# Moving part of the one-hot key construction from the Vector engine to the Scalar engine

A Trainium2 kernel in raw Bass, reviewed for correctness before it was run.

## The reference

~~~python
import numpy as np
import jax
import jax.numpy as jnp
def _softmax(x, axis=-1):
    return jax.nn.softmax(x, axis=axis)
def _gelu(x):
    return jax.nn.gelu(x, approximate=True)
def _silu(x):
    return jax.nn.silu(x)
def _sigmoid(x):
    return jax.nn.sigmoid(x)
def _layernorm(x, axis=-1, eps=1e-05):
    m = jnp.mean(x, axis=axis, keepdims=True)
    v = jnp.var(x, axis=axis, keepdims=True)
    return (x - m) / jnp.sqrt(v + eps)
def _scatter_add(tgt, idx, src, axis=0):
    return tgt.at[idx].add(src)
def _segment_sum(src, seg, n):
    return jax.ops.segment_sum(src, seg, n)
kernel_name = 'mk_gnn_resnorm_d1_gnn_r8_f7e9a5'
def setup_inputs(seed: int=0):
    np.random.seed(seed)
    _w = jnp.asarray
    def _rec_inputs():
        import jax
        import jax.numpy as jnp
        _gk = jax.random.key(seed)
        x = -0.000202 + 1 * jax.random.normal(jax.random.fold_in(_gk, 1), (12500, 64), jnp.float32)
        src = jax.random.randint(jax.random.fold_in(_gk, 2), (400000,), 0, 12500, jnp.int32)
        dst = jax.random.randint(jax.random.fold_in(_gk, 3), (400000,), 0, 12500, jnp.int32)
        _o = jnp.argsort(dst, stable=True)
        src = src[_o]
        dst = dst[_o]
        edge_attr_64 = -8.16379e-05 + 0.999858 * jax.random.normal(jax.random.fold_in(_gk, 12), (400000, 64), jnp.float32)
        edge_weight1 = jax.random.uniform(jax.random.fold_in(_gk, 13), (400000, 1), jnp.float32, 0.0, 0.999999)
        return (x, src, dst, edge_attr_64, edge_weight1)
    x, src, dst, edge_attr_64, edge_weight1 = _rec_inputs()
    def _L0_gnn_setup():
        import jax, jax.numpy as jnp
        import numpy as np
        N_SRC = 12500
        N_DST = 12500
        N_EDGES = 200000
        HID = 64
        key = jax.random.key(seed)
        ks = jax.random.split(key, 7)
        feat_src = jax.random.normal(ks[0], (N_SRC, HID), dtype=jnp.float32)
        review_feat = jax.random.normal(ks[1], (N_EDGES, HID), dtype=jnp.float32)
        edge_w = jax.random.uniform(ks[2], (N_EDGES, 1), dtype=jnp.float32)
        bound = float(np.sqrt(6.0 / (HID + HID)))
        node_w = jax.random.uniform(ks[3], (HID, HID), dtype=jnp.float32, minval=-bound, maxval=bound)
        review_w = jax.random.uniform(ks[4], (HID, HID), dtype=jnp.float32, minval=-bound, maxval=bound)
        src_idx = jax.random.randint(ks[5], (N_EDGES,), 0, N_SRC, dtype=jnp.int32)
        dst_idx = jax.random.randint(ks[6], (N_EDGES,), 0, N_DST, dtype=jnp.int32)
        return {'feat_src': feat_src, 'review_feat': review_feat, 'edge_w': edge_w, 'node_w': node_w, 'review_w': review_w, 'src_idx': src_idx, 'dst_idx': dst_idx}
    _L0_gnn_all = _L0_gnn_setup()
    _L0_gnn_in = {k: v for k, v in _L0_gnn_all.items() if k in ('node_w', 'review_w')}
    del _L0_gnn_all
    return {'x': x, 'src': src, 'dst': dst, 'edge_attr_64': edge_attr_64, 'edge_weight1': edge_weight1, 'L0_gnn_node_w': _L0_gnn_in['node_w'], 'L0_gnn_review_w': _L0_gnn_in['review_w']}
def reference(x, src, dst, edge_attr_64, edge_weight1, L0_gnn_node_w, L0_gnn_review_w):
    import jax
    import jax.numpy as jnp
    def _L0_gnn_ref(feat_src, review_feat, edge_w, node_w, review_w, src_idx, dst_idx):
        import jax, jax.numpy as jnp
        import numpy as np
        N_SRC = 12500
        N_DST = 12500
        N_EDGES = 200000
        HID = 64
        h = feat_src @ node_w.T
        rf = review_feat @ review_w.T
        m = (h[src_idx] + rf) * edge_w
        return jax.ops.segment_sum(m, dst_idx, num_segments=N_DST)
    x = _layernorm(x + _L0_gnn_ref(x, edge_attr_64, edge_weight1, L0_gnn_node_w, L0_gnn_review_w, src, dst), axis=-1)
    return x
_drawn_inputs = setup_inputs
def setup_inputs(seed=0):
    import zlib
    import numpy as np
    out = dict(_drawn_inputs(seed))
    spreads = {}
    factors = {}
    for name, (base, spread) in spreads.items():
        noise = np.random.default_rng([zlib.crc32(name.encode()), seed]).standard_normal(out[name].shape)
        drawn = base * np.exp(spread * noise) if base else spread * noise
        out[name] = jnp.asarray(drawn.astype(out[name].dtype))
    for name, factor in factors.items():
        out[name] = (out[name] * factor).astype(out[name].dtype)
    return out
~~~

## The kernel before

This version passed the check below.

Parts that the change does not touch are left out, as marked.

~~~python
from collections import namedtuple
from contextlib import ExitStack
import concourse.bass as bass
from concourse import mybir
ALU = mybir.AluOpType
ACT = mybir.ActivationFunctionType
F32 = mybir.dt.float32
F16 = mybir.dt.float16
BF16 = mybir.dt.bfloat16
F32R = mybir.dt.float32r
I32 = mybir.dt.int32
I16 = mybir.dt.int16
U32 = mybir.dt.uint32
AX_X = mybir.AxisListType.X
P = 128
LO_BITS = 7
TILES = 25
CHUNK_SLOTS = 2
PARTS = 5
PART_BUFS = 3
WIN = 128
WIN_SHIFT = 7
W_HIGH = -(1 << 12)
SPAN = 7
UT = 16
PAD = 32
SUB = 8
FAR = -1000.0
LN_EPS = 1e-5
D = 3
GW = 21
RG = 6
ROUNDS = 20
GATHERED = 4
SUMMED = 6
SPILLS = 8
HOT_BUFS = 6
ATTR_BUFS = 2
NOWHERE = 1000.0
PORTIONS_AT = (4, 8, 12, 16, 20)
SUM_G, MULTIPLY_G, SUM_A, MULTIPLY_A, TURN = 4, 8, 12, 16, 8
def build(nc, x, src, dst, attr, weight, node_w, review_w, out):
    NODES, F = x.shape
    EDGES = src.shape[0]
    CHUNK = P * TILES
    ALL_CHUNKS = EDGES // CHUNK
    PER_PART = TILES // PARTS
    UNIT = UT * P
    HI = (NODES - 1) // P + 1
    QUADS = P // PAD
    STACK = UT // QUADS
    KEYS = HI * D
    NS = GW * D
    EVACS = GW // 2 + 1
    RW = RG * GW
    FIRST_NODE = NODES - ROUNDS * RW * D
    G_UNITS = ROUNDS * GATHERED
    FROM = G_UNITS * UNIT
    A_UNITS = (EDGES - FROM - 1) // UNIT + 1
    A_FROM = EDGES - A_UNITS * UNIT
    A_EXTRA = (FROM - A_FROM) // P
    SAMPLES = A_UNITS * UT
    ROW0 = A_FROM // P
    G_LANES, A_LANES = GATHERED * UT, SUMMED * UT
    LANES = max(G_LANES, A_LANES)
    BATCH = max(GATHERED, SUMMED)
    LAST_A = A_UNITS - (ROUNDS - 1) * SUMMED
    CELLS = 4
    SPILL_NS = SPILLS * D
    assert STACK * SUB == PAD and SPAN <= SUB
    assert EDGES == ALL_CHUNKS * CHUNK and 2 * F == P and EDGES % P == 0
    assert TILES == PARTS * PER_PART and WIN == 1 << WIN_SHIFT and P == 1 << LO_BITS
    assert GW % 2 == 1 and RG % 2 == 0 and RW % HOT_BUFS == 0 and RW <= P and CELLS * RW <= 512
    assert ROUNDS % 2 == 0 and ROUNDS >= 4 and KEYS % 2 == 0 and KEYS <= 512
    assert 0 < LAST_A <= SUMMED and G_UNITS <= P and A_UNITS <= P and SAMPLES % 4 == 0 and SAMPLES // 4 <= 512
    assert 0 <= A_EXTRA < UT and FIRST_NODE >= 0 and SPILLS % 2 == 0 and SPILLS <= GW
    MAX_WINDOWS = (NODES - 1) // WIN + 1
    ALL_WINDOWS = MAX_WINDOWS * ALL_CHUNKS
    J = 8
    edges = [*range(0, HI, J), HI]
    blocks = [(h, until - h) for h, until in zip(edges, edges[1:])]
    BLOCKS = len(blocks)
    ACT_BLOCKS = BLOCKS // 2 + 1
    BY_P = NODES // P
    with ExitStack() as ctx:
        def sb(name, shape, dt=F32):
            return ctx.enter_context(nc.sbuf_tensor(name, shape, dt))
        def ps(name, shape, dt=F32):
            return ctx.enter_context(nc.psum_tensor(name, shape, dt))
        def sem(name):
            return ctx.enter_context(nc.semaphore(name))
# ... lines 92 to 110 left out
        quad_of = sb("quad_of", [LANES, P])
        all_ones = sb("all_ones", [P, P])
        part_i = sb("part_i", [P, 2], I32)
        part_f = sb("part_f", [P, 3])
# ... lines 115 to 122 left out
        a_slot_hot = sb("a_slot_hot", [P, WIN])
        g_slots = sb("g_slots", [P, 2 * F])
        a_slots = sb("a_slots", [P, F])
        sample_tab = sb("sample_tab", [P, SAMPLES], I16)
        compared = sb("compared", [RW, SAMPLES], BF16)
        b_all = sb("b_all", [RW, ROUNDS])
        bias_all = sb("bias_all", [RW, ROUNDS])
        start_all = sb("start_all", [RW, ROUNDS])
        over_all = sb("over_all", [RW, ROUNDS])
        less = sb("less", [RW, 4])
        row_i = sb("row_i", [RW, 1], I32)
        run_i = sb("run_i", [RW, 1], I32)
        dst_row = sb("dst_row", [RW, P], I32)
        run_src = sb("run_src", [RW, P], I32)
        run_dst = sb("run_dst", [RW, P], I32)
        run_w = sb("run_w", [RW, P])
        off = sb("off", [RW, P])
        off2 = sb("off2", [RW, P])
        KEY, LO, W_LOW, W_TOP = range(CELLS)
        packed = sb("packed", [P, CELLS, P])
        cols = [sb(f"cols{b}", [P, CELLS, RW]) for b in range(2)]
        hot_key = [sb(f"hot_key{b}", [P, KEYS], F32R) for b in range(HOT_BUFS)]
        hot_lo = [sb(f"hot_lo{b}", [P, 2, P], F32R) for b in range(HOT_BUFS)]
        tri = sb("tri", [RW, RW])
        rank = sb("rank", [RW, 2, ROUNDS])
        chosen = sb("chosen", [RW, SPILLS, ROUNDS])
        taken = sb("taken", [RW, SPILLS, ROUNDS])
        spill_of = sb("spill_of", [RW, 2, SPILLS])
        lane_bad = sb("lane_bad", [RW, 1])
        spill_b = sb("spill_b", [SPILLS, 2])
        spill_i = sb("spill_i", [SPILLS, 1], I32)
        spill_tab = sb("spill_tab", [1, SPILLS], I32)
        bad_tab = sb("bad_tab", [1, 4])
        column = sb("column", [P, WIN])
        count16 = sb("count16", [P, KEYS], F16)
        ident = sb("ident", [P, P])
        eps = sb("eps", [P, 1])
        g_tab = sb("g_tab", [1, G_UNITS], I32)
        a_tab = sb("a_tab", [1, A_UNITS], I32)
        flag_tab = sb("flag_tab", [1, 1], I32)
        ok_tab = sb("ok_tab", [1, 1], I32)
        w_t = sb("w_t", [2 * F, 2 * F])
        w_mean = sb("w_mean", [2 * F, 1])
        x_total = packed[:, 0, 0:HI]
        room = counts[:, :, :, :].rearrange("p b h n -> p (b h n)")
        ROOM = 2 * HI * NS
        def part(at, np_, shape, dt=F32):
# ... lines 170 to 172 left out
            flat = room[0:np_, at:at + size]
            flat = flat.bitcast(dt) if dt != F32 else flat
            return at + size, flat.rearrange("p (a b) -> p a b", a=shape[0])
        at, u_dst = part(0, G_UNITS, [UT, P], I32)
        at, u_lo_hi = part(at, G_UNITS, [2, UT])
# ... lines 178 to 256 left out
        run_ready = sem("run_ready")
        runs_landed = sem("runs_landed")
        prep_step = sem("prep_step")
        prepared = sem("prepared")
        turned = sem("turned")
        cols_ready = sem("cols_ready")
        gathered = [sem(f"gathered{s}") for s in range(GATHERED)]
        g_attr_landed = [sem(f"g_attr_landed{s}") for s in range(ATTR_BUFS)]
        a_attr_landed = [sem(f"a_attr_landed{s}") for s in range(ATTR_BUFS)]
        g_hot_made = sem("g_hot_made")
        a_hot_made = sem("a_hot_made")
        g_slot_hot_made = sem("g_slot_hot_made")
        a_slot_hot_made = sem("a_slot_hot_made")
        g_summed = sem("g_summed")
        a_summed = sem("a_summed")
        g_copied = sem("g_copied")
        a_copied = sem("a_copied")
        g_multiplied = sem("g_multiplied")
        a_multiplied = sem("a_multiplied")
        added = sem("added")
        hot_ready = sem("hot_ready")
        counted = sem("counted")
        counts_read = sem("counts_read")
        x_summed = sem("x_summed")
        x_added = sem("x_added")
        spill_step = sem("spill_step")
        spill_totals = sem("spill_totals")
        spill_ranked = sem("spill_ranked")
        spill_chosen = sem("spill_chosen")
        spill_found = sem("spill_found")
        spill_ready = sem("spill_ready")
        spill_landed = sem("spill_landed")
        spill_checked = sem("spill_checked")
        spill_bad = sem("spill_bad")
        ok_ready = sem("ok_ready")
        gathers_begun = sem("gathers_begun")
        general_go = sem("general_go")
        general_done = sem("general_done")
        chunk_dst_loaded = sem("chunk_dst_loaded")
        chunk_cols = sem("chunk_cols")
        chunk_turned = sem("chunk_turned")
        chunk_tables = sem("chunk_tables")
        src_landed = [sem(f"src_landed{s}") for s in range(CHUNK_SLOTS)]
# ... lines 300 to 320 left out
        def by_partition(dram, c):
            return dram[bass.ds(c * CHUNK, CHUNK)].rearrange("(p k) -> p k", k=TILES)
        weights = weight.rearrange("e a -> (e a)")
        def is_narrow(eng):
            return eng.value_load(flag_tab[0:1, 0:1], min_val=0, max_val=1)
        def is_ok(eng):
            eng.wait_ge(ok_ready, 1)
            return eng.value_load(ok_tab[0:1, 0:1], min_val=0, max_val=1)
        Round = namedtuple("Round", "r p")
        def first(at, g):
            return at.r * RW + g * GW
        def evacs_before(at, g):
            return at.r * (RG * EVACS) + g * EVACS
        def group_no(at, g):
            return at.r * RG + g
        def windows_of(at, g):
            return SPILLS if isinstance(at.r, int) and at.r == ROUNDS - 1 and g == RG else GW
        def a_units(at):
            return LAST_A if isinstance(at.r, int) and at.r == ROUNDS - 1 else SUMMED
        PER_ROUND = GATHERED + SUMMED + 2 * RG
        BEGUN_ADDS = 3
# ... lines 342 to 447 left out
        def _(pool):
# ... lines 449 to 462 left out
            def gather_row(q):
# ... lines 464 to 468 left out
                ).then_inc(row_landed, 16)
            def gather_runs_to(tiles, index, landed):
                for tile, dram in zip(tiles, (src, dst, weights)):
                    pool.indirect_dma_start(
# ... lines 473 to 561 left out
        def _(dve):
# ... lines 563 to 591 left out
            def take_src(q, p):
                dve.wait_ge(g_read, q + 1)
                dve.tensor_copy(g_src_cols[p][:, :], g_turn_ps[:, 0:G_LANES]).then_inc(src_ready, 1)
            def make_hot_of(hot_tile, cols_tile, i, made, n):
                hot = hot_tile[:, :, 0:QUADS * PAD].rearrange("p q (j c) -> p q j c", j=QUADS)[:, :, :, 0:SPAN]
                shape = [P, STACK, QUADS, SPAN]
                rel, w = (cols_tile[:, n_, i * UT:(i + 1) * UT].rearrange("p (q j) -> p q j", q=STACK)
                          .unsqueeze(3).to_broadcast(shape) for n_ in range(2))
                number = column[:, 0:SPAN].unsqueeze(1).unsqueeze(1).to_broadcast(shape)
                dve.tensor_tensor(hot, number, rel, ALU.is_equal).then_inc(made, 1)
                dve.wait_ge(made, n * 2 + 1)
                dve.tensor_tensor(hot, hot, w, ALU.mult).then_inc(made, 1)
            def make_g_hot(at, i):
                u = at.r * GATHERED + i
# ... lines 606 to 630 left out
            def add_a(at, i):
                u = at.r * SUMMED + i
                base = dve.value_load(a_tab[0:1, bass.ds(u, 1)], min_val=0, max_val=NODES - 1)
                dve.wait_ge(added, adds_before(at, i) + (1 if i < GATHERED else 0))
                dve.wait_ge(a_multiplied, u + 2)
                dve.tensor_tensor(sums[F:2 * F, bass.ds(base, WIN)], sums[F:2 * F, bass.ds(base, WIN)], a_window_ps,
                                  ALU.add).then_inc(added, 1)
            def add_x(at, g):
# ... lines 639 to 641 left out
                for half in range(2):
                    dve.wait_ge(added, before + half)
                    made = dve.tensor_tensor(to, to, x_ps[half * F:(half + 1) * F, 0:NS], ALU.add)
                    made.then_inc(added, 1)
            def add_spills():
                before = adds_before(Round(ROUNDS - 1, 1), RG)
                dve.wait_ge(x_summed, ROUNDS * RG + 2)
                for s in range(SPILLS):
                    node = dve.value_load(spill_tab[0:1, s:s + 1], min_val=0, max_val=NODES - 1)
                    to = sums[0:F, bass.ds(node, D)]
                    for half in range(2):
                        dve.wait_ge(added, before + 2 * s + half)
                        dve.tensor_tensor(to, to, x_ps[half * F:(half + 1) * F, s * D:(s + 1) * D], ALU.add
                                          ).then_inc(added, 1)
                dve.wait_ge(added, before + 2 * SPILLS)
            def find_rows(q):
                half = 0.5 * SAMPLES - 1.0 + ROW0
# ... lines 659 to 673 left out
            def prepare_runs(n, b, before):
# ... lines 675 to 677 left out
                dve.tensor_scalar(t, dst_i, b, 1.0, ALU.subtract, ALU.subtract)
                dve.tensor_scalar(pack_i[:, KEY, :], src_i, LO_BITS, None, ALU.arith_shift_right)
                dve.tensor_scalar(pack_i[:, LO, :], src_i, P - 1, None, ALU.bitwise_and)
                dve.tensor_scalar(pack_i[:, W_TOP, :], w_i.bitcast(I32), W_HIGH, None, ALU.bitwise_and
# ... lines 682 to 685 left out
                dve.tensor_tensor(pack[:, W_LOW, :], w_i, pack[:, W_TOP, :], ALU.subtract)
                dve.scalar_tensor_tensor(pack[:, KEY, :], pack_i[:, KEY, :], float(D), t, ALU.mult, ALU.add
                                         ).then_inc(prep_step, 1)
                dve.wait_ge(prep_step, before + 2)
                dve.tensor_scalar(far, far, 1.5, NOWHERE, ALU.is_gt, ALU.mult).then_inc(prep_step, 1)
                dve.wait_ge(prep_step, before + 4)
                dve.scalar_tensor_tensor(pack[:, KEY, :], pack[:, KEY, :], 1.0, far, ALU.add, ALU.add
                                         ).then_inc(prepared, 1)
            def prepare(q):
                dve.wait_ge(runs_landed, (q + 1) * 48)
                if not isinstance(q, int) or q >= 1:
                    dve.wait_ge(turned, q)
                over = over_all[:, bass.ds(q, 1)]
                prepare_runs(RW, b_all[:, bass.ds(q, 1)], q * 5)
                dve.tensor_scalar(over, off[:, P - 1:P], 1.5, None, ALU.is_lt).then_inc(prep_step, 1)
                dve.wait_ge(prep_step, q * 5 + 5)
                dve.scalar_tensor_tensor(over, start_all[:, bass.ds(q, 1)], float(EDGES - P), over,
                                         ALU.is_lt, ALU.mult)
            def make_hot(at, g, k):
                h, j = (g * GW + k) % HOT_BUFS, (g % RG) * GW + k
                cols_ = cols[at.p if g < RG else 1 - at.p]
                n = first(at, g) + k
                if k == 0 and g % RG == 0:
                    dve.wait_ge(cols_ready, at.r + g // RG + 1)
                if not isinstance(n, int) or n >= HOT_BUFS:
                    dve.wait_ge(counted, n - HOT_BUFS + 1)
                dve.tensor_scalar(hot_key[h][:, :], count16[:, :], cols_[:, KEY, j:j + 1], None, ALU.is_equal)
                dve.scalar_tensor_tensor(
                    hot_lo[h][:, :, :], count16[:, 0:P].unsqueeze(1).to_broadcast([P, 2, P]), cols_[:, LO, j:j + 1],
                    cols_[:, W_LOW:W_TOP + 1, j].unsqueeze(2).to_broadcast([P, 2, P]), ALU.is_equal, ALU.mult
                ).then_inc(hot_ready, 1)
            spill_steps = 0
            def spill_did(ins):
                nonlocal spill_steps
                spill_steps += 1
                ins.then_inc(spill_step, 1)
                dve.wait_ge(spill_step, spill_steps)
            def total_spills():
                spill_did(dve.tensor_scalar(chosen[:, 0, :], start_all[:, :], float(EDGES - 2 * P), None, ALU.is_gt))
                dve.tensor_tensor_scan(rank[:, 0, :], all_ones[0:RW, 0:ROUNDS], over_all[:, :], 0.0, ALU.mult, ALU.add)
                spill_did(dve.tensor_tensor(chosen[:, 0, :], chosen[:, 0, :], over_all[:, :], ALU.mult))
                dve.tensor_reduce(lane_bad[:, :], chosen[:, 0, :], AX_X, ALU.add)
                dve.tensor_tensor(rank[:, 1, :], rank[:, 0, :], over_all[:, :], ALU.subtract).then_inc(spill_totals, 1)
            def choose_spills():
                dve.wait_ge(spill_ranked, 1)
                shape = [RW, SPILLS, ROUNDS]
                spill_did(dve.tensor_scalar(rank[:, 1, :], rank[:, 1, :], turn_ps[0:RW, 0:1], None, ALU.add))
                dve.tensor_scalar(bad_tab[:, 0:1], turn_ps[0:1, 1:2], float(SPILLS), None, ALU.is_gt)
                spill_did(dve.tensor_tensor(chosen[:, :, :], rank[:, 1, :].unsqueeze(1).to_broadcast(shape),
                                            column[0:RW, 0:SPILLS].unsqueeze(2).to_broadcast(shape), ALU.is_equal))
                spill_did(dve.tensor_tensor(chosen[:, :, :], chosen[:, :, :],
                                            over_all[:, :].unsqueeze(1).to_broadcast(shape), ALU.mult))
# ... lines 738 to 747 left out
            def find_spills():
                dve.wait_ge(spill_found, 1)
                dve.tensor_scalar(spill_b[:, 0:1], turn_ps[0:SPILLS, 1:2], -NOWHERE, None, ALU.add)
                dve.tensor_scalar(spill_tab[:, :], turn_ps[0:1, 2:2 + SPILLS], -NOWHERE, 0.0, ALU.add, ALU.max)
                dve.tensor_scalar(bad_tab[:, 1:2], turn_ps[0:1, 2 + SPILLS:3 + SPILLS], 0.0, None, ALU.is_gt)
                dve.tensor_scalar(spill_i[:, :], turn_ps[0:SPILLS, 0:1], float(P), float(EDGES - P), ALU.add, ALU.min
                                  ).then_inc(spill_ready, 1)
            def prepare_spills():
                dve.wait_ge(spill_landed, 48)
                prepare_runs(SPILLS, spill_b[:, 0:1], ROUNDS * 5)
                dve.tensor_scalar(spill_b[:, 1:2], off[0:SPILLS, P - 1:P], 1.5, None, ALU.is_lt).then_inc(spill_checked, 1)
            def judge_spills():
                dve.wait_ge(spill_bad, 1)
                spill_did(dve.tensor_scalar(bad_tab[:, 2:3], turn_ps[0:1, 0:1], 1.0, None, ALU.mult))
                spill_did(dve.tensor_reduce(bad_tab[:, 3:4], bad_tab[:, 0:3], AX_X, ALU.add))
                dve.tensor_scalar(ok_tab[:, :], bad_tab[:, 3:4], 0.0, None, ALU.is_equal).then_inc(ok_ready, 1)
            def add_chunk(c, s, r, first=None):
                base = dve.value_load(base_tab[0:1, 0, bass.ds(c, 1)], min_val=0, max_val=NODES - 1)
                if first is None:
                    first = dve.value_load(window_tab[0:1, 0, bass.ds(c, 1)], min_val=0, max_val=ALL_WINDOWS)
                until = dve.value_load(window_tab[0:1, 0, bass.ds(c + 1, 1)], min_val=0, max_val=ALL_WINDOWS)
                dve.wait_ge(edge_landed[s], (r + 1) * 48)
                dve.wait_ge(left_ready, first + c + 1)
                dve.tensor_scalar(dst_left[:, 0, :], dst_sb[:, s, :], lo_all[:, 0, bass.ds(c, 1)], None, ALU.subtract
                                  ).then_inc(left_ready, 1)
                with dve.Fori(first, until) as w:
                    dve.wait_ge(left_ready, w + c + 2)
                    for q in range(PARTS):
                        if q >= PART_BUFS:
                            dve.wait_ge(part_used[q - PART_BUFS], w + 1)
                        for i in range(PER_PART):
                            k = q * PER_PART + i
                            made = dve.tensor_scalar(scatter[:, q % PART_BUFS, i * WIN:(i + 1) * WIN], column[:, :],
                                                     dst_left[:, 0, k:k + 1], w_sb[:, s, k:k + 1],
                                                     ALU.is_equal, ALU.mult)
                        made.then_inc(scatter_ready[q], 1)
                    dve.wait_ge(window_summed, w + 1)
                    dve.wait_ge(window_added, w + 1)
# ... lines 786 to 817 left out
            def total_nodes():
                dve.wait_ge(x_tab_loaded, 32 if NODES % P else 16)
                for h0, j in blocks:
                    made = dve.tensor_reduce(x_total[:, h0:h0 + j], x_tab[:, h0:h0 + j, :], AX_X, ALU.add)
                made.then_inc(totals_ready, 1)
                dve.wait_ge(totals_ready, 1)
            def centre(b):
# ... lines 825 to 914 left out
            step(dve.tensor_reduce(worst[:, 0, 3:4], worst[:, 0, 0:3], AX_X, ALU.max))
            dve.tensor_scalar(flag_tab[:, 0:1], worst[:, 0, 3:4], 0.0, None, ALU.is_equal).then_inc(tables_ready, 1)
            dve.wait_ge(w_turned, 1)
            step(dve.tensor_reduce(w_mean[:, :], w_t_ps[:, 0:F], AX_X, ALU.add))
            step(dve.tensor_scalar(w_mean[:, :], w_mean[:, :], 1.0 / F, None, ALU.mult))
            for a in range(2):
                made = dve.tensor_scalar(w_t[:, a * F:(a + 1) * F], w_t_ps[:, 0:F], w_mean[:, 0:1], None, ALU.subtract)
            made.then_inc(w_t_ready, 1)
            dve.wait_ge(tables_ready, 1)
            narrow = is_narrow(dve)
            with dve.If(narrow == 1):
# ... lines 926 to 935 left out
                def step_of(at, g):
# ... lines 937 to 951 left out
                    for k in range(HOT_BUFS, GW + HOT_BUFS):
# ... lines 953 to 973 left out
                        if k == 24 and has_a:
                            add_a(at, g)
                            if later_a:
                                make_a_slot_hot(*next_unit(at, g, SUMMED))
                        if k < GW and k < windows_of(at, c):
                            make_hot(at, c, k)
                        elif k >= GW and not (last and c == RG):
                            make_hot(at, c + 1, k - GW)
                    add_x(at, g)
                def round_of(at):
                    for g in range(RG):
                        step_of(at, g)
                each_round(dve, round_of)
# ... lines 987 to 994 left out
                dve.memset(sums[:, :], 0.0).then_inc(general_go, 1)
                dve.wait_ge(general_go, 1)
                make_chunk_tables()
                until = each_chunk(dve, add_chunk)
                dve.wait_ge(window_added, until + 1)
                dve.sem_inc(general_done, 1)
            dve.sem_inc(sums_ready, 1)
            finish()
        @block.scalar
        def _(act):
            def read_g(q, p):
                act.wait_ge(g_turned, q + 1)
                act.activation(g_slot_dst[p][:, :], g_first_ps, ACT.Identity, bias=part_f[:, 1:2])
                act.activation(g_cols[p][:, :, :].rearrange("p n t -> p (n t)"), g_turn_ps[:, G_LANES:3 * G_LANES],
                               ACT.Copy).then_inc(g_read, 1)
            def read_a(q, p):
                act.wait_ge(a_turned, q + 1)
                act.activation(a_slot_dst[p][:, :], a_first_ps, ACT.Identity, bias=part_f[:, 1:2])
                act.activation(a_cols[p][:, :, :].rearrange("p n t -> p (n t)"), a_turn_ps, ACT.Copy).then_inc(a_read, 1)
            def read_cols(q, p, n=RW):
                act.wait_ge(turned, q + 1)
                act.activation(cols[p][:, :, 0:n], turn_ps[:, 0:CELLS * n].rearrange("p (q t) -> p q t", q=CELLS), ACT.Copy
                               ).then_inc(cols_ready, 1)
            def compare(q):
                if not isinstance(q, int) or q >= 1:
                    act.wait_ge(row_ready, q)
                act.activation(compared[:, :], sample_tab[0:RW, :], ACT.Sign, bias=bias_all[:, bass.ds(q, 1)],
                               accum_out=less[:, 0:1]).then_inc(compared_all, 1)
            def copy_g(at, i):
                u = at.r * GATHERED + i
                act.wait_ge(g_summed, u + 1 + GATHERED)
                act.wait_ge(g_multiplied, u + 1)
                act.activation(g_slots[:, :], g_slots_ps, ACT.Copy).then_inc(g_copied, 1)
            def copy_a(at, i):
                u = at.r * SUMMED + i
                act.wait_ge(a_summed, u + 1 + ATTR_BUFS)
                act.wait_ge(a_multiplied, u + 1)
                act.activation(a_slots[:, :], a_slots_ps, ACT.Copy).then_inc(a_copied, 1)
            def read_counts(at, g, e):
                n = min(2, windows_of(at, g) - 2 * e)
                act.wait_ge(counted, first(at, g) + (2 * e + n))
                no = group_no(at, g)
                if e == 0 and (not isinstance(no, int) or no >= 1):
                    act.wait_ge(x_summed, no)
                to = counts[:, g % 2, :, 2 * e * D:(2 * e + n) * D].rearrange("p h (a d) -> p a h d", d=D)
                act.activation(to, count_ps[(g + e) % 2][:, 0:n, 0:KEYS].rearrange("p a (h d) -> p a h d", d=D), ACT.Copy
                               ).then_inc(counts_read, 1)
            act.wait_ge(consts_ready, 1)
            read_g(0, 0)
            act.wait_ge(samples_spread, 1)
            for h in range(2):
                last = act.activation(sample_tab[:, h * (SAMPLES // 2):(h + 1) * (SAMPLES // 2)]
                                      .rearrange("p (a s) -> p a s", a=2),
                                      count_ps[h][:, :, 0:SAMPLES // 4], ACT.Copy)
            last.then_inc(samples_read, 1)
            act.wait_ge(samples_read, 1)
            compare(0)
            read_a(0, 0)
            act.wait_ge(u_dst_loaded, 16)
            act.dma_start(x_tab[:, 0:BY_P, :], x[0:BY_P * P, :].rearrange("(h l) f -> l h f", l=P)
                          ).then_inc(x_tab_loaded, 16)
            if BY_P < HI:
                act.dma_start(x_tab[0:NODES - BY_P * P, BY_P, :], x[BY_P * P:NODES, :]).then_inc(x_tab_loaded, 16)
            act.wait_ge(tables_ready, 1)
            with act.If(is_narrow(act) == 1):
                read_cols(0, 0)
                for e in range(EVACS):
                    read_counts(Round(0, 0), 0, e)
                def step_of(at, g):
                    last = is_last(at)
                    c = g + 1
                    evacs = (windows_of(at, c) + 1) // 2
                    for e in range(EVACS):
                        if e < evacs:
                            read_counts(at, c, e)
                        if e == 1 and g < GATHERED:
                            copy_g(at, g)
                        if e == 2 and g == 0 and not last:
                            compare(at.r + 1)
                        if e == 3:
                            if g == 1 and not last:
                                read_g(at.r + 1, 1 - at.p)
                            if g == 2 and not last:
                                read_a(at.r + 1, 1 - at.p)
                            if g == 4 and not last:
                                read_cols(at.r + 1, 1 - at.p)
                            if g == 3 and last:
                                read_cols(at.r + 1, 1 - at.p, SPILLS)
                        if e == 5 and g < a_units(at):
                            copy_a(at, g)
                def round_of(at):
                    for g in range(RG):
                        step_of(at, g)
                each_round(act, round_of)
            for n, (h0, j) in enumerate(blocks):
                act.wait_ge(out_added, n + 1)
                if n >= 2:
                    act.wait_ge(var_ready, n - 1)
                act.activation(square[:, n % 2, 0:j, :], x_tab[:, h0:h0 + j, :], ACT.Square).then_inc(squared, 1)
                act.wait_ge(var_ready, n + 1)
                act.activation(std[:, h0:h0 + j], var[:, h0:h0 + j], ACT.Sqrt, bias=eps[:, :], scale=1.0 / F
                               ).then_inc(std_ready, 1)
            for n, (h0, j) in enumerate(blocks[0:ACT_BLOCKS]):
                act.wait_ge(rstd_ready, n + 1)
                for h in range(h0, h0 + j):
                    last = act.activation(x_tab[:, h, :], x_tab[:, h, :], ACT.Copy, scale=rstd[:, h:h + 1])
                last.then_inc(act_scaled, 1)
        @block.tensor
        def _(pe):
            def turn_g(q):
                pe.wait_ge(g_prepared, q + 1)
                if not isinstance(q, int) or q >= 1:
                    pe.wait_ge(cols_ready, q)
                n = G_LANES
                pe.matmul(g_first_ps, quad_of[0:n, :], g_first_at[:, 0, :], start=True, stop=False)
                pe.matmul(g_first_ps, all_ones[0:n, :], g_first_at[:, 1, :], start=False, stop=True)
                for k, from_ in enumerate((g_src, g_rel, g_stage_w)):
                    done = pe.transpose(g_turn_ps[:, k * n:(k + 1) * n], from_[:, :], ident[0:n, 0:n])
                done.then_inc(g_turned, 1)
            def turn_a(q):
                pe.wait_ge(a_prepared, q + 1)
                pe.wait_ge(g_read, q + 1)
                pe.wait_ge(src_ready, q + 1)
                n = A_LANES if not isinstance(q, int) or q < ROUNDS - 1 else LAST_A * UT
                pe.matmul(a_first_ps, quad_of[0:n, :], a_first_at[0:n, 0, :], start=True, stop=False)
                pe.matmul(a_first_ps, all_ones[0:n, :], a_first_at[0:n, 1, :], start=False, stop=True)
# ... lines 1121 to 1159 left out
            def multiply_a(at, i):
                u = at.r * SUMMED + i
                pe.wait_ge(a_copied, u + 2)
                pe.wait_ge(a_slot_hot_made, u + 1)
                pe.wait_ge(added, adds_before(at, i) + (1 if i < GATHERED else -2))
                pe.matmul(a_window_ps, a_slots[:, :], a_slot_hot[:, :], start=True, stop=True).then_inc(a_multiplied, 1)
            def sum_chunk(c, s, r, first=None):
                if first is None:
                    first = pe.value_load(window_tab[0:1, 0, bass.ds(c, 1)], min_val=0, max_val=ALL_WINDOWS)
                until = pe.value_load(window_tab[0:1, 0, bass.ds(c + 1, 1)], min_val=0, max_val=ALL_WINDOWS)
                with pe.Fori(first, until) as w:
                    pe.wait_ge(edge_landed[s], (r + 1) * 48)
                    pe.wait_ge(window_added, w + 1)
                    for k in range(TILES):
                        if k % PER_PART == 0:
                            pe.wait_ge(scatter_ready[k // PER_PART], w + 1)
                            pe.wait_ge(chunk_gathered[s][k // PER_PART], (r + 1) * (16 * PER_PART))
                        q, i = divmod(k, PER_PART)
                        done = pe.matmul(window_ps[:, 0:WIN], chunk_rows[:, s, k, :],
                                         scatter[:, q % PART_BUFS, i * WIN:(i + 1) * WIN],
                                         start=(k == 0), stop=(k == TILES - 1))
                        if i == PER_PART - 1 and q < PARTS - PART_BUFS:
                            done.then_inc(part_used[q], 1)
                    done.then_inc(window_summed, 1)
                return until
            def count_window(at, g, k):
                n, h = first(at, g) + k, (g * GW + k) % HOT_BUFS
                e = k // 2
                pe.wait_ge(hot_ready, n + 1)
                if k % 2 == 0:
                    before = evacs_before(at, g) + e
                    if not isinstance(before, int) or before >= 2:
                        pe.wait_ge(counts_read, before - 1)
                for i in range(2):
                    done = pe.matmul(count_ps[(g + e) % 2][:, k % 2, 0:KEYS], hot_lo[h][:, i, :], hot_key[h][:, :],
                                     start=(i == 0), stop=(i == 1))
                done.then_inc(counted, 1)
            def sum_x(at, g, pieces, n=NS):
                for hi in pieces:
                    if hi == 0:
                        no = group_no(at, g)
                        pe.wait_ge(counts_read, evacs_before(at, g) + (windows_of(at, g) + 1) // 2)
                        if not isinstance(no, int) or no >= 1:
                            pe.wait_ge(added, adds_before(at, g))
                    half = hi % 2
                    done = pe.matmul(x_ps[half * F:(half + 1) * F, 0:n], x_tab[:, hi, :], counts[:, g % 2, hi, 0:n],
                                     start=(hi < 2), stop=(hi >= HI - 2))
                    if hi == HI - 1:
                        done.then_inc(x_summed, 1)
            def multiply_out():
                pe.wait_ge(sums_ready, 1)
# ... lines 1211 to 1226 left out
            for n in range(4):
                done = pe.matmul(count_ps[n // 2][:, n % 2, 0:SAMPLES // 4], all_ones[0:A_UNITS, :],
                                 a_diag[:, n * (UT // 4):(n + 1) * (UT // 4), :].rearrange("p t u -> p (t u)"),
                                 start=True, stop=True)
# ... lines 1231 to 1246 left out
            with pe.If(is_narrow(pe) == 1):
                for k in range(GW):
                    count_window(Round(0, 0), 0, k)
                pe.wait_ge(x_tab_loaded, 32 if NODES % P else 16)
                def step_of(at, g):
                    last = is_last(at)
# ... lines 1253 to 1255 left out
                    for k in range(GW):
                        if k == SUM_G and g < GATHERED:
                            sum_g(at, g)
                        if k == TURN:
# ... lines 1260 to 1265 left out
                            if last and g == 0:
                                pe.wait_ge(spill_totals, 1)
                                pe.wait_ge(cols_ready, ROUNDS)
                                pe.matmul(turn_ps[0:RW, 0:1], tri[:, :], rank[:, 0, ROUNDS - 1:ROUNDS],
                                          start=True, stop=True)
# ... lines 1271 to 1283 left out
                            if last and g == 4:
                                pe.wait_ge(spill_checked, 1)
                                pe.wait_ge(cols_ready, ROUNDS + 1)
                                pe.matmul(turn_ps[0:1, 0:1], spill_b[:, 1:2], all_ones[0:SPILLS, 0:1],
                                          start=True, stop=True).then_inc(spill_bad, 1)
# ... lines 1289 to 1304 left out
            with pe.Else():
                pe.wait_ge(x_tab_loaded, 32 if NODES % P else 16)
            with pe.If(is_ok(pe) == 0):
                pe.wait_ge(chunk_cols, 1)
# ... lines 1309 to 1316 left out
INPUTS = ["x", "src", "dst", "edge_attr_64", "edge_weight1", "L0_gnn_node_w", "L0_gnn_review_w"]
def kernel(**inputs):
# ... lines 1319 to 1323 left out
    for name in INPUTS:
        a = np.ascontiguousarray(inputs[name])
        arrays[name] = a
        args.append(nc.dram_tensor(name, a.shape, mybir.dt.from_np(a.dtype), kind="ExternalInput").ap())
    out = nc.dram_tensor("out", arrays["x"].shape, F32, kind="ExternalOutput").ap()
# ... lines 1329 to 1332 left out
~~~

## The change

The window-count pipeline builds two one-hot operands per window on the Vector engine. This version hands the key one-hot of windows 1, 5, 9, 13 and 17 of every 21-window group to the Scalar engine, which forms `Abs(count16 - key)` and then `Relu(1 - that)`. `read_cols` also saves a negated copy of the keys so that they can serve as a per-partition bias. A new semaphore tells the Tensor engine when a Scalar-made key is ready, so that the Vector engine is relieved of some of its work.

~~~diff
--- before.py
+++ after.py
@@ -34,8 +34,9 @@
 GATHERED = 4
 SUMMED = 6
 SPILLS = 8
 HOT_BUFS = 6
+ACT_KEYS = (1, 5, 9, 13, 17)
 ATTR_BUFS = 2
 NOWHERE = 1000.0
 PORTIONS_AT = (4, 8, 12, 16, 20)
 SUM_G, MULTIPLY_G, SUM_A, MULTIPLY_A, TURN = 4, 8, 12, 16, 8
@@ -140,8 +141,10 @@
         off2 = sb("off2", [RW, P])
         KEY, LO, W_LOW, W_TOP = range(CELLS)
         packed = sb("packed", [P, CELLS, P])
         cols = [sb(f"cols{b}", [P, CELLS, RW]) for b in range(2)]
+        neg_key = [sb(f"neg_key{b}", [P, RW]) for b in range(2)]
+        far_key = sb("far_key", [P, KEYS], F16)
         hot_key = [sb(f"hot_key{b}", [P, KEYS], F32R) for b in range(HOT_BUFS)]
         hot_lo = [sb(f"hot_lo{b}", [P, 2, P], F32R) for b in range(HOT_BUFS)]
         tri = sb("tri", [RW, RW])
         rank = sb("rank", [RW, 2, ROUNDS])
@@ -274,8 +277,10 @@
         g_multiplied = sem("g_multiplied")
         a_multiplied = sem("a_multiplied")
         added = sem("added")
         hot_ready = sem("hot_ready")
+        far_made = sem("far_made")
+        act_key_ready = sem("act_key_ready")
         counted = sem("counted")
         counts_read = sem("counts_read")
         x_summed = sem("x_summed")
         x_added = sem("x_added")
@@ -708,9 +713,10 @@
                 if k == 0 and g % RG == 0:
                     dve.wait_ge(cols_ready, at.r + g // RG + 1)
                 if not isinstance(n, int) or n >= HOT_BUFS:
                     dve.wait_ge(counted, n - HOT_BUFS + 1)
-                dve.tensor_scalar(hot_key[h][:, :], count16[:, :], cols_[:, KEY, j:j + 1], None, ALU.is_equal)
+                if k not in ACT_KEYS:
+                    dve.tensor_scalar(hot_key[h][:, :], count16[:, :], cols_[:, KEY, j:j + 1], None, ALU.is_equal)
                 dve.scalar_tensor_tensor(
                     hot_lo[h][:, :, :], count16[:, 0:P].unsqueeze(1).to_broadcast([P, 2, P]), cols_[:, LO, j:j + 1],
                     cols_[:, W_LOW:W_TOP + 1, j].unsqueeze(2).to_broadcast([P, 2, P]), ALU.is_equal, ALU.mult
                 ).then_inc(hot_ready, 1)
@@ -1012,10 +1018,35 @@
                 act.activation(a_slot_dst[p][:, :], a_first_ps, ACT.Identity, bias=part_f[:, 1:2])
                 act.activation(a_cols[p][:, :, :].rearrange("p n t -> p (n t)"), a_turn_ps, ACT.Copy).then_inc(a_read, 1)
             def read_cols(q, p, n=RW):
                 act.wait_ge(turned, q + 1)
+                act.activation(neg_key[p][:, 0:n], turn_ps[:, KEY * n:(KEY + 1) * n], ACT.Copy, scale=-1.0)
                 act.activation(cols[p][:, :, 0:n], turn_ps[:, 0:CELLS * n].rearrange("p (q t) -> p q t", q=CELLS), ACT.Copy
                                ).then_inc(cols_ready, 1)
+            def keys_before(at, g, k):
+                return (at.r * RG + g) * len(ACT_KEYS) + sum(i < k for i in ACT_KEYS)
+            def make_key(at, g, k):
+                h, j = (g * GW + k) % HOT_BUFS, (g % RG) * GW + k
+                n, made = first(at, g) + k, keys_before(at, g, k)
+                neg = neg_key[at.p if g < RG else 1 - at.p]
+                if g % RG == 0 and k == ACT_KEYS[0]:
+                    act.wait_ge(cols_ready, at.r + g // RG + 1)
+                if not isinstance(n, int) or n >= HOT_BUFS:
+                    act.wait_ge(counted, n - HOT_BUFS + 1)
+                if not isinstance(made, int) or made >= 1:
+                    act.wait_ge(act_key_ready, made)
+                act.activation(far_key[:, :], count16[:, :], ACT.Abs, bias=neg[:, j:j + 1]).then_inc(far_made, 1)
+                act.wait_ge(far_made, made + 1)
+                act.activation(hot_key[h][:, :], far_key[:, :], ACT.Relu, bias=all_ones[:, 0:1], scale=-1.0
+                               ).then_inc(act_key_ready, 1)
+            def keys_after(at, g, e):
+                for ahead in (2 * e + HOT_BUFS, 2 * e + HOT_BUFS + 1):
+                    at_g, at_k = g + ahead // GW, ahead % GW
+                    over = isinstance(at.r, int) and at.r * RG + at_g > ROUNDS * RG
+                    if e == EVACS - 1 and ahead > 2 * e + HOT_BUFS:
+                        continue
+                    if at_k in ACT_KEYS and not over and at_k < windows_of(at, at_g):
+                        make_key(at, at_g, at_k)
             def compare(q):
                 if not isinstance(q, int) or q >= 1:
                     act.wait_ge(row_ready, q)
                 act.activation(compared[:, :], sample_tab[0:RW, :], ACT.Sign, bias=bias_all[:, bass.ds(q, 1)],
@@ -1057,17 +1088,27 @@
                 act.dma_start(x_tab[0:NODES - BY_P * P, BY_P, :], x[BY_P * P:NODES, :]).then_inc(x_tab_loaded, 16)
             act.wait_ge(tables_ready, 1)
             with act.If(is_narrow(act) == 1):
                 read_cols(0, 0)
+                for w in ACT_KEYS:
+                    if w < HOT_BUFS:
+                        make_key(Round(0, 0), 0, w)
                 for e in range(EVACS):
                     read_counts(Round(0, 0), 0, e)
+                    keys_after(Round(0, 0), 0, e)
                 def step_of(at, g):
                     last = is_last(at)
                     c = g + 1
                     evacs = (windows_of(at, c) + 1) // 2
                     for e in range(EVACS):
                         if e < evacs:
                             read_counts(at, c, e)
+                            if not (last and c == RG):
+                                keys_after(at, c, e)
+                            else:
+                                for ahead in (2 * e + HOT_BUFS, 2 * e + HOT_BUFS + 1):
+                                    if ahead in ACT_KEYS and ahead < SPILLS:
+                                        make_key(at, c, ahead)
                         if e == 1 and g < GATHERED:
                             copy_g(at, g)
                         if e == 2 and g == 0 and not last:
                             compare(at.r + 1)
@@ -1185,8 +1226,10 @@
             def count_window(at, g, k):
                 n, h = first(at, g) + k, (g * GW + k) % HOT_BUFS
                 e = k // 2
                 pe.wait_ge(hot_ready, n + 1)
+                if k in ACT_KEYS:
+                    pe.wait_ge(act_key_ready, (at.r * RG + g) * len(ACT_KEYS) + ACT_KEYS.index(k) + 1)
                 if k % 2 == 0:
                     before = evacs_before(at, g) + e
                     if not isinstance(before, int) or before >= 2:
                         pe.wait_ge(counts_read, before - 1)
~~~

## The check

The check is the build for the chip, then a run in the instruction-level simulator with its race detector on. The run must end, and the outputs must be finite and agree with the reference within bounds. The ways it can end:

A. it passes
B. a data race: two accesses to the same memory (SBUF, PSUM or DRAM) that nothing orders, a PSUM bank conflict among them
C. a semaphore race: a wait that different increments can meet, or an increment or clear that is not ordered with a wait and can change what the wait sees
D. deadlock or hang: instructions wait on each other for ever, whether the build finds the cycle, the simulator stops, or the run times out
E. NaN or inf turns up in an output or on the way
F. wrong values: finite, but they differ from the reference by more than the check allows
G. a read of memory that was never written or still holds another tile's data, or an access out of bounds
H. the build refuses the kernel: no space, an operand or instruction that the hardware rules do not allow, or a check of the builder such as low-precision accumulation
I. the chip stops the program with an error

## The review, before the run

**hot_key ring (two writers now).** Slot `h` is rewritten every six windows.
- ACT writes window n only after `act.wait_ge(counted, n - HOT_BUFS + 1)`, so PE has finished reading window n-6.
- A DVE write to the same slot at n-6 is also covered, through `hot_ready`, then PE, then `counted`.
- In the other direction, DVE keeps its own `counted` wait. PE waited for `act_key_ready` before producing that count, so an older ACT write is ordered too.
- The first uses, windows 1 and 5, have no predecessor.

**Counts of act_key_ready.** `make_key` calls must occur in window order.
- The prologue makes keys 1 and 5 of group 0.
- `keys_after` at evacuation e covers windows 2e+6 and 2e+7: 9 at e=1, 13 at e=3, 17 at e=5, 22 (next group's 1) at e=8 and 26 (next group's 5) at e=10. Window 27 is skipped at e=10, so nothing is made twice.
- PE waits for `(at.r * RG + g) * len(ACT_KEYS) + ACT_KEYS.index(k) + 1`, the matching ordinal. Group 7 of round r equals group 1 of round r+1 in this formula.
- In the last round, `over` is false at 19·6+6 = 120, so spill keys 1 and 5 are made during c=5. The spill branch tests 6, 7 and upward against `ahead < SPILLS` and makes none. The total is 602, and the spill windows below 8 need exactly keys 1 and 5.

**Deadlock.** After `read_counts(e)`, ACT has already seen 2e+2 windows counted, and the two candidate keys need 2e+1 and 2e+2. At e=10 both sides need 21. PE window 2e' already needs evacuation e'-2:
- Window 8 needs evacuation 2, and key 9 comes at e=1.
- Window 12 needs evacuation 4, and key 13 comes at e=3.
- Window 16 needs evacuation 6, and key 17 comes at e=5.
- The next group's window 0 needs evacuation 9, and its key 1 comes at e=8.
- The next group's window 4 needs that group's evacuation 0, and key 5 comes at the earlier e=10.

Every new PE wait on ACT is therefore implied by progress PE already required, `copy_g`, `read_g` and `read_cols` included.

**neg_key.** It is double-buffered like `cols`. It is written before the instruction that increments `cols_ready`, and `make_key` waits `at.r + g // RG + 1` at the first key of each round. Key 1 of group 6 is made at g=4, e=8. `read_cols` runs at g=4, e=3, or at g=3 in the last round, so ACT does not wait on its own future. Rewriting a buffer follows reads already confirmed by `far_made`. With n=8, only columns 1 and 5 are read.

**turn_ps.** The extra read sits after `wait_ge(turned, q + 1)` and before the `cols_ready` increment that frees the bank, so no new bank overlap appears.

**far_key.** Read-after-write is closed by `far_made >= made + 1`. Write-after-read is closed by `act_key_ready >= made`.

**Numerics.** Keys and counts are integers. Ordinary far keys add 1000 to a few hundred at most, which F16 holds exactly. An unused spill lane with base near -1000 reaches about 2,300, which may round but stays far above 1 and below F16 overflow. The result is exactly 1 or 0, as `is_equal` gave. The Trainium skill (ScalarE: Activation LUTs) gives ACTIVATE as func(scale·in + bias) with per-partition pointers allowed, so the bias sign is right. It lists relu, copy and abs among the functions in every set.

**Least trusted place.** ACT reads `count16` for the first time, and the lines that write it are not shown. ACT has passed `consts_ready`, `tables_ready` and `turned`. The last follows DVE's `prepared`, so any constant that DVE made or had waited for before the first preparation is ordered. A later write inside the narrow branch would not be. `all_ones` is safe if its fill is one write, because `samples_spread` follows PE matmuls that read it.

**Space.** `neg_key` and `far_key` add about 1.6 KB per partition, and two more semaphores are used. The existing aliasing hints that SBUF is not generous, but nothing shown puts it over the limit.

A 86%, B 4%, C 1%, D 2%, E 1%, F 2%, G 1%, H 3%, I 0%.

Forecast: A

## The result

The version passed the check. It also gave the right result on a Trainium2 chip.

## An earlier try

An earlier version of this change failed with a data race:

~~~text
RaceCondition: Single-core race (core 0)
READ(neg_key0) without proper synchronization with prior op WRITE(neg_key0) which is Activation instruction #10, but this READ is only synchronized with Activation instructions through #7.
Prior Instruction I-6157 : ACT Activation wait:S[turned]>=1 out=[dt.float32@neg_key0_set:[[126, 128], [1, 126]]] in=[dt.float32@turn_ps_set:[[512, 128], [1, 126]], 0, -1, 0] func=ActivationFunctionType.Copy 
Current Instruction I-6159 : ACT Activation out=[dt.float16@far_key_set:[[294, 128], [1, 294]]] in=[dt.float16@count16_set:[[294, 128], [1, 294]], dt.float32@neg_key0_set+1:[[126, 128], [1, 1]], 1, 0] func=ActivationFunctionType.Abs  update:S[far_made]++1
~~~

From that version to this one:

~~~diff
--- before.py
+++ after.py
@@ -1022,20 +1022,24 @@
                 act.activation(neg_key[p][:, 0:n], turn_ps[:, KEY * n:(KEY + 1) * n], ACT.Copy, scale=-1.0)
                 act.activation(cols[p][:, :, 0:n], turn_ps[:, 0:CELLS * n].rearrange("p (q t) -> p q t", q=CELLS), ACT.Copy
                                ).then_inc(cols_ready, 1)
             def keys_before(at, g, k):
                 return (at.r * RG + g) * len(ACT_KEYS) + sum(i < k for i in ACT_KEYS)
             def make_key(at, g, k):
                 h, j = (g * GW + k) % HOT_BUFS, (g % RG) * GW + k
                 n, made = first(at, g) + k, keys_before(at, g, k)
                 neg = neg_key[at.p if g < RG else 1 - at.p]
+                if g % RG == 0 and k == ACT_KEYS[0]:
+                    act.wait_ge(cols_ready, at.r + g // RG + 1)
                 if not isinstance(n, int) or n >= HOT_BUFS:
                     act.wait_ge(counted, n - HOT_BUFS + 1)
+                if not isinstance(made, int) or made >= 1:
+                    act.wait_ge(act_key_ready, made)
                 act.activation(far_key[:, :], count16[:, :], ACT.Abs, bias=neg[:, j:j + 1]).then_inc(far_made, 1)
                 act.wait_ge(far_made, made + 1)
                 act.activation(hot_key[h][:, :], far_key[:, :], ACT.Relu, bias=all_ones[:, 0:1], scale=-1.0
                                ).then_inc(act_key_ready, 1)
             def keys_after(at, g, e):
                 for ahead in (2 * e + HOT_BUFS, 2 * e + HOT_BUFS + 1):
                     at_g, at_k = g + ahead // GW, ahead % GW
                     over = isinstance(at.r, int) and at.r * RG + at_g > ROUNDS * RG
                     if e == EVACS - 1 and ahead > 2 * e + HOT_BUFS:
~~~

## Which parts matter

Each of these was run through the same check:

- the change without its part at lines 1070 to 1189 (from `if e == 1 and g < GATHERED:`) of the kernel before: failed with a data race ("RaceCondition: Single-core race (core 0) / READ(hot_key1) without proper synchronization with prior op WRITE(hot_key1) which is Activation instruction #13, but this READ is only synchronized with Activation instructions through #11. / Prior Instruction I-6162 : ACT Activation wait:S[far_made]>=1 out=[dt.float32r@hot_key1_set:[[294, 128], [1, 294]]] in=[dt.float16@far_key_set:[[294, 128], [1, 294]], dt.float32@all_ones_set:[[128, 128], [1, 1]], -1, 0] func=ActivationFunctionType.Relu  update:S[act_key_ready]++1")

## Why

The version passed because each new hand-over between engines, and each one inside the Scalar engine, is covered by a semaphore wait. Two of these places are decided by runs. The rest rests on counting.

**neg_key, written and read by ACT.** `read_cols` writes `neg_key` with a Copy that increments nothing. The `cols` Copy after it increments `cols_ready`. `make_key` then uses a column of `neg_key` as a bias.

The earlier try had no wait between them and failed: "READ(neg_key0) without proper synchronization with prior op WRITE(neg_key0) which is Activation instruction #10". Program order on one engine did not count as ordering. This version adds `act.wait_ge(cols_ready, at.r + g // RG + 1)` at the first key of each round. The increment sits one instruction after the write, so reaching it covers the write.

The wait can be met. Key 1 of group 6 is made at step g=4, e=8, and waits for r+2. `read_cols(at.r + 1, …)` stands at g=4, e=3, or at g=3 in the last round, both earlier in ACT's code.

**hot_key, written by ACT and read by PE.** `hot_ready` now speaks only for the DVE half in these windows. The order comes from the `pe.wait_ge(act_key_ready, …)` line in `count_window`.

The run without the part at lines 1070 to 1189 loses that wait and, by line position, also the `make_key` calls in `step_of`. It failed on `hot_key1`, written by the Relu, Activation #13, with the read covered only through #11. By order of code #10 and #11 are the two Copies of `read_cols(0, 0)`, and #12 and #13 are Abs and Relu of window 1 in group 0. That key is made in the prologue, so the lost `step_of` calls cannot explain the message. The lost PE wait does.

Counting says window 1 of group 0 is the window that depends on this wait alone. Later keys stand in ACT's code before an evacuation that PE already waits for through `counts_read`. For example, key 9 comes after evacuation 1, and window 8 needs evacuation 2. Dropping the wait for later windows only was not run.

**Slots used again.** ACT waits `counted >= n - HOT_BUFS + 1` before rewriting a `hot_key` slot, and DVE keeps the same wait. DVE's window 7 reuses slot 1, the slot of window 1. It needs `counted` at 2, which PE reaches only after its `act_key_ready` wait.

**far_key.** `far_made >= made + 1` orders the Abs before the Relu. `act_key_ready >= made` orders the previous Relu's read before the next Abs overwrites the buffer. The second wait arrived together with the `cols_ready` wait. The earlier try stopped at `neg_key` first, so no run shows what happens without it.

**Counts.** Each full group makes five keys, in window order. The last spill group makes keys 1 and 5 during c=5, since 19·6+6 is 120 and `over` is false. The total is 602, and PE's last wait is 600+2.

`keys_after` runs after an evacuation that saw 2e+2 windows counted, while its two keys need 2e+1 and 2e+2. At e=10 only 21 windows are counted. The `continue` there skips window 27, which is window 6 of the next group and is visited again at that group's e=0. If 6 were in `ACT_KEYS`, that key would be made twice without the skip (not run).

**Numbers.** Keys that can match are integers below 294, and keys marked far have 1000 added. An F16 distance is exact where it decides between 0 and 1, and `Relu(1 - distance)` gives the 1 or 0 that `is_equal` gave.

The lines that write `count16` and fill `all_ones` are left out. The pass with the race detector on is the evidence that ACT's reads of them are ordered.

## On a chip

The version gave the right result on a Trainium2 chip, so nothing is open for correctness on that run, but no timing was shown and whether moving the work pays is unknown. A simulator pass alone would leave open the active activation table: the Trainium skill (ScalarE: Activation LUTs) says a function missing from the active set gives wrong values without a fault, that the compiler back end normally places the load, and that relu, abs and copy are in every set.

## The review in hindsight

The forecast was right. The deciding step was the `neg_key` paragraph: "It is written before the instruction that increments `cols_ready`, and `make_key` waits" for it. The earlier try shows that without this wait the detector reports a race, although both instructions are on ACT. Closing `far_key` in both directions and counting to 602 keys were sound as well.

There is one real flaw: "Every new PE wait on ACT is therefore implied by progress PE already required". The list above that sentence covers windows 8, 12 and 16 and the next group's 0 and 4, but not window 1 of group 0. PE reaches that window with no `counts_read` wait, because `before` is 0 at window 0 and an odd window has no such wait, so nothing else orders it after ACT's Relu. The run with the part left out failed on `hot_key1`, which is that slot. The conclusion about deadlock still stands, because ACT makes keys 1 and 5 there before it waits for any `counted` value.

## What to carry to other kernels

When half of an operand pair moves to another engine, the old ready semaphore no longer speaks for that half. Give the new writer its own semaphore and make the consumer wait on it, and check the first trip separately, because the waits that order later trips may not exist yet. On one engine, treat a write followed by a read as unordered until a wait or an explicit drain covers it, including a small buffer used as a per-partition bias: the detector reported exactly that here.
